# A change to a kernel

A Trainium2 kernel in raw Bass. Each change is traced through the code before it is run; then its result is given, and at the end why.

## The inputs

The reference program's inputs, by name, type and shape:

~~~text
x: float32 [12500, 16]
src: int32 [412500]
dst: int32 [412500]
edge_attr_8: float32 [412500, 8]
edge_weight: float32 [412500]
L0_gnn_W1: float32 [32, 16]
L0_gnn_b1: float32 [32]
L0_gnn_W2: float32 [16, 32]
L0_gnn_b2: float32 [16]
L1_gnn_node_enc_w0: float32 [16, 64]
L1_gnn_node_enc_b0: float32 [64]
L1_gnn_node_enc_w1: float32 [64, 64]
L1_gnn_node_enc_b1: float32 [64]
L1_gnn_node_enc_g: float32 [64]
L1_gnn_node_enc_beta: float32 [64]
L1_gnn_edge_enc_w0: float32 [8, 64]
L1_gnn_edge_enc_b0: float32 [64]
L1_gnn_edge_enc_w1: float32 [64, 64]
L1_gnn_edge_enc_b1: float32 [64]
L1_gnn_edge_enc_g: float32 [64]
L1_gnn_edge_enc_beta: float32 [64]
L1_gnn_edge_blk_w0: float32 [2, 192, 64]
L1_gnn_edge_blk_b0: float32 [2, 64]
L1_gnn_edge_blk_w1: float32 [2, 64, 64]
L1_gnn_edge_blk_b1: float32 [2, 64]
L1_gnn_edge_blk_g: float32 [2, 64]
L1_gnn_edge_blk_beta: float32 [2, 64]
L1_gnn_node_blk_w0: float32 [2, 128, 64]
L1_gnn_node_blk_b0: float32 [2, 64]
L1_gnn_node_blk_w1: float32 [2, 64, 64]
L1_gnn_node_blk_b1: float32 [2, 64]
L1_gnn_node_blk_g: float32 [2, 64]
L1_gnn_node_blk_beta: float32 [2, 64]
L1_gnn_dec_w0: float32 [64, 64]
L1_gnn_dec_b0: float32 [64]
L1_gnn_dec_w1: float32 [64, 16]
L1_gnn_dec_b1: float32 [16]
~~~

## The kernel

This version passes the check below. Parts that the changes do not touch are left out, as marked.

~~~python
import itertools
import concourse.bass as bass
from concourse import mybir
from contextlib import ExitStack
F32, I32, BF16, F16 = mybir.dt.float32, mybir.dt.int32, mybir.dt.bfloat16, mybir.dt.float16
ACT = mybir.ActivationFunctionType
ALU = mybir.AluOpType
AX = mybir.AxisListType
N = 12500
E = 412500
C = 98
NP = 128 * C
G = 8
NIT = 404
NT = NIT * G
NIST = 403
NB = 26
NTP = 128 * NB
NTL = NT - (NB - 1) * 128
TABW = 258
EPS = 1e-5
MAGIC = 1597463007.0
# ... lines 23 to 28 stand in the diff
    with nc.Block() as block:
        for e, go in progs.items():
            {"tensor": block.tensor, "vector": block.vector, "scalar": block.scalar,
             "gpsimd": block.gpsimd, "sync": block.sync}[e](go)
class Mark:
    def __init__(self, sem):
        self.sem, self.base = sem, 0
    def __call__(self, n):
        return self.sem, self.base + n
    def passed(self, n):
        self.base += n
def bc(ap, shape):
    return ap.to_broadcast(shape)
def build(nc, a, out):
    ctx = ExitStack()
    with ctx:
        def sbuf(c, name, shape, dt=F32):
            return c.enter_context(nc.sbuf_tensor(name, shape, dt))
        def dram(name, shape, dt=F32):
            return nc.dram_tensor(name, shape, dt, kind="Internal").ap()
        def mark(name):
# ... lines 50 to 55 stand in the diff
        seg128_d = dram("seg128_d", (128, NT, 128))
        seg48_d = dram("seg48_d", (128, NT, 48))
        seg64_d = dram("seg64_d", (128, NT, 64))
        solo_d = dram("solo_d", (NTP,), BF16)
        xs_d = dram("xs_d", (NP, 16))
        ys_d = dram("ys_d", (NP, 16))
        ta_d = dram("ta_d", (NP, 64))
        tb_d = dram("tb_d", (NP + 128, 192), BF16)
        none_d = dram("none_d", (128, 64))
# ... lines 65 to 67 left out
        ps = [pair[i // 2][:, 512 * (i % 2):512 * (i % 2) + 512] for i in range(6)]
        psw = ctx.enter_context(nc.psum_tensor("psw", [128, 1024], F32))
        ident = sbuf(ctx, "ident", [128, 128])
        iow = sbuf(ctx, "iow", [128, 128])
        iop = sbuf(ctx, "iop", [128, 1])
# ... lines 73 to 113 left out
        NA = sbuf(ctx, "NA", [128, 2, C, 64])
# ... lines 115 to 124 left out
        def newton(eng, y, v, t, m):
# ... lines 126 to 128 left out
            for _ in range(3):
# ... lines 130 to 133 left out
                eng.drain()
                last = eng.scalar_tensor_tensor(out=y, in0=m, scalar=1.5, in1=y, op0=ALU.add, op1=ALU.mult)
# ... lines 136 to 142 stand in the diff
        dnat, wnat = tab[:, :, 0:128].bitcast(I32), tab[:, :, 128:256]
        def tables():
            with ExitStack() as c:
                iowi = sbuf(c, "iowi", [128, 128], I32)
# ... lines 147 to 169 left out
                row = sbuf(c, "row", [1, C + 1])
# ... lines 171 to 175 left out
                own = sbuf(c, "own", [128, 2, NB])
# ... lines 177 to 348 left out
        colT = kept[:, 0:NIT * XP]
        ys = kept[:, NIT * XP:NIT * XP + C * 16].rearrange("p (c f) -> p c f", f=16)
        def weights():
            with ExitStack() as c:
# ... lines 353 to 355 left out
                DC = 7
# ... lines 357 to 361 left out
                xs = ys
                behind = NB * TABW + NB * 64
# ... lines 364 to 369 stand in the diff
                w0t = [sbuf(c, f"w0t{i}", [128, 64]) for i in range(2)]
                bct = [sbuf(c, f"bct{i}", [64, 1]) for i in range(2)]
# ... lines 372 to 375 left out
                SPLITS = [(e_b1[i], b1t[i], 64, 8) for i in range(3)] + [(n_b1[i], b1t[3 + i], 64, 8) for i in range(3)] + [
# ... lines 377 to 379 left out
                d_w, d_wa, d_x, d_dl, d_out = [mark(f"d_{n}") for n in ("w", "wa", "x", "dl", "out2")]
# ... lines 381 to 396 left out
                def sp(eng):
                    eng.dma_start(xf[:, :, :], a["x"].rearrange("(p c) f -> p c f", p=128)).then_inc(d_x.sem, 16)
                    eng.dma_start(dsl, a["dst_s"]).then_inc(d_dl.sem, 16)
                    eng.dma_start(bsl[:, :], a["base_s"].partition_broadcast(128)).then_inc(d_dl.sem, 16)
                    eng.dma_start(srch[:, :], a["src_h"]).then_inc(d_sh.sem, 16)
                    eng.dma_start(colT[:, :].bitcast(I32), a["src_c"]).then_inc(d_sh.sem, 16)
                    eng.dma_start(srcT[:, :], a["src_s"]).then_inc(d_out.sem, 16)
                    eng.dma_start(dl_d.rearrange("(p n) -> p n", p=128), dlb.rearrange("p q e -> p (q e)")).then_inc(d_out.sem, 16)
                    eng.dma_start(solo[:, :], solo_d[0:NT].partition_broadcast(128)).then_inc(d_out.sem, 16)
                    eng.wait_ge(*v_dl(1))
                    eng.dma_start(ew[:, :], a["ew_s"]).then_inc(d_out.sem, 16)
# ... lines 408 to 422 left out
                    for n, (dst, _, _, _) in enumerate(SPLITS):
                        for k in range(3):
                            eng.wait_ge(*v_third(3 * n + k + 1))
# ... lines 426 to 435 stand in the diff
                    for i in range(2):
                        eng.dma_start(gct[i][0:64, :], colv(gsrc[i])).then_inc(d_wa.sem, 16)
                        eng.dma_start(gct[i][64:128, :], colv(gsrc[i])).then_inc(d_wa.sem, 16)
                        eng.dma_start(bct[i][:, :], colv(besrc[i])).then_inc(d_wa.sem, 16)
                    for i in range(3):
                        eng.dma_start(e_g[i], gsrc[i].partition_broadcast(128)).then_inc(d_wa.sem, 16)
                        eng.dma_start(e_be[i][:, :], besrc[i].partition_broadcast(128)).then_inc(d_wa.sem, 16)
                        eng.dma_start(n_g[i][:, :], ngsrc[i].partition_broadcast(128)).then_inc(d_wa.sem, 16)
                        eng.dma_start(n_be[i][:, :], nbsrc[i].partition_broadcast(128)).then_inc(d_wa.sem, 16)
# ... lines 445 to 458 left out
                    eng.dma_start(d_b1[:, :], a["L1_gnn_dec_b1"].partition_broadcast(128)).then_inc(d_wa.sem, 16)
# ... lines 460 to 463 left out
                    eng.dma_start(g_b2[:, :], a["L0_gnn_b2"].partition_broadcast(128)).then_inc(d_wa.sem, 16)
                    eng.wait_ge(*g_blank(1))
                    eng.dma_start(seg48_d.rearrange("w t f -> w (t f)")[:, (NT - 14 * G) * 48:NT * 48].rearrange("w (b e) -> w b e", e=224),
                                  bc(blank[:, :].rearrange("p (o e) -> p o e", o=1), [128, 24, 224])).then_inc(d_blank.sem, 16)
# ... lines 468 to 488 left out
                def degrees(eng, n):
# ... lines 490 to 492 left out
                        node = nodei[:, lo:lo + DC].rearrange("p (c o) -> p c o", o=1)
# ... lines 494 to 511 left out
                def split(eng, n):
                    _, left, W, times = SPLITS[n]
                    for k in range(3):
                        eng.drain()
                        eng.tensor_copy(third[n][k][:, :].rearrange("o (s f) -> o s f", s=times),
                                        bc(left[:, :].rearrange("o (s f) -> o s f", s=1), [1, times, W])).then_inc(v_third.sem, 1)
                        if k < 2:
# ... lines 519 to 526 stand in the diff
                    eng.tensor_scalar(to[:, :], to[:, :], -ROUND, None, ALU.add)
                    eng.drain()
                def centred(eng, i):
                    eng.reduce_sum(mm[i][:, :], w1t[i][:, :], axis=AX.X)
# ... lines 531 to 545 left out
                def dve(eng):
# ... lines 547 to 552 left out
                    eng.memset(d_w0[:, :], 0.0).then_inc(v_zero.sem, 1)
                    eng.memset(d_w1[:, :], 0.0).then_inc(v_zero.sem, 1)
# ... lines 555 to 566 stand in the diff
                            eng.wait_ge(*d_w(16 * N_SP))
                        if 3 <= n < 9:
# ... lines 569 to 598 left out
        def turns(k, d):
            return (NIST - k + d - 1) // d
        def stage(j, off):
            return not isinstance(j, int) or 0 <= j - off < NIST
        def done(eng, sem, j, off):
            v = j - (off - 1)
            if not isinstance(v, int) or v > 0:
                eng.wait_ge(sem.sem, v + sem.base)
        def landed(eng, sems, n, i, b, off):
            d = len(sems)
            gen = i * (8 // d) + (b - off) // d
            if not isinstance(gen, int) or gen >= 0:
                m = sems[(b - off) % d]
                eng.wait_ge(m.sem, (gen + 1) * (16 * n) + m.base)
        def halves(eng, m, j, off, n):
# ... lines 614 to 619 stand in the diff
        def onehot(eng, P, columns, j):
            return eng.tensor_tensor(P[:, :, :], bc(columns.rearrange("p (o e) -> p o e", o=1), [128, G, 128]),
                                     bc(dlT[:, bass.ds(j * G, G)].rearrange("p (s o) -> p s o", o=1), [128, G, 128]),
                                     ALU.is_equal)
        L_BW, L_Z, L_PT, L_PRE = 2, 2, 3, 4
        v_p, p_seg, a_seg, a_h, p_pre, p_x, a_sq, v_ln, v_msg = [
            mark(f"e_{n}") for n in ("vp", "pseg", "aseg", "ah", "ppre", "px", "asq", "vln", "vmsg")]
# ... lines 627 to 632 stand in the diff
        v_ix, s_blank = mark("e_vix"), mark("e_blank")
        s_g, s_z, s_at, s_so, s_ro, s_dl, s_bw = [[mark(f"e_{n}{b}") for b in range(m)]
                                                  for n, m in (("g", 8), ("z", 4), ("at", 2), ("so", 2), ("ro", 2), ("dl", 2), ("bw", 4))]
        def gather_lasts(eng, seg_d, FS):
# ... lines 637 to 639 left out
            for q in range(E):
                eng.indirect_dma_start(
                    out=early[:, q, :], out_offset=None, in_=seg_d.rearrange("w t f -> (w t) f"),
                    in_offset=bass.IndirectOffsetOnAxis(ap=lidx[:, q:q + 1], axis=0)).then_inc(s_last[q // 4].sem, 16)
        def conv_loop(tag, table, blank=False):
            FG, FS, GA = 16, 48, G - XP
            L_GA, L_LN, L_SEG, L_ST = 3, 5, 6, 7
            held = ys[:, :, :]
            seg_rows = seg48_d.rearrange("w t f -> w (t f)")
            with ExitStack() as c:
                def many(name, shape, dt=F32, n=2):
                    return [sbuf(c, f"{tag}_{name}{b}", shape, dt) for b in range(n)]
                columns = ps[4][:, 0:128]
                ix = many("ix", [128, G], I32, n=8)
                gt = many("gt", [128, G, FG], n=8)
# ... lines 655 to 657 left out
                Oh, dl = many("Oh", [128, GN, XP * 128], BF16), many("dl", [128, 2 * XP * 128], F16)
                part = [sbuf(c, f"{tag}_part{k}", [128, GN, FG, GL], BF16) for k in range(3)]
                left = sbuf(c, f"{tag}_left", [128, GN, FG, GL])
                own = sbuf(c, f"{tag}_sel", [128, XP, FG, GL])
# ... lines 662 to 687 left out
                def dve(eng):
# ... lines 689 to 693 left out
                    def chosen(j, k, k8):
                        done(eng, p_u, j, L_LN)
                        for t in range(XP):
                            last = eng.scalar_tensor_tensor(
                                out=own[:, t, :, :], in0=bc(iow[:, 0:GL].rearrange("p (f l) -> p f l", f=1), [128, FG, GL]),
                                scalar=colT[:, bass.ds((j - L_LN) * XP + t, 1)],
                                in1=near_out(k, t).rearrange("p (f l) -> p f l", l=GL), op0=ALU.is_equal, op1=ALU.mult)
                        last.then_inc(v_red.sem, 1)
                        eng.drain()
                        eng.reduce_sum(gt[k8][:, GA:G, :], own[:, :, :, :], axis=AX.X)
                        eng.drain()
# ... lines 705 to 709 left out
                    def step(j, i, b):
# ... lines 711 to 723 left out
                        if stage(j, L_PT):
                            eng.wait_ge(s_dl[h].sem, (i * 2 + t // 4 + 1) * 16 + s_dl[h].base)
                            done(eng, p_u, j, L_PT + 2)
                            expanded(h, t, 0, 4)
                        if stage(j, L_LN):
                            halves(eng, a_part, j, L_LN, 1)
                            eng.tensor_tensor(rest[:, :, :], R[k][:, :, :], Rp[k][:, :, 0, :], ALU.subtract).then_inc(v_rest.sem, 1)
                        if stage(j, L_PT):
                            expanded(h, t, 4, GN).then_inc(v_pt.sem, 1)
                        if stage(j, L_LN):
                            halves(eng, a_part, j, L_LN, 2)
                            eng.tensor_tensor(Rp[k][:, :, 2, :], rest[:, :, :], Rp[k][:, :, 1, :], ALU.subtract).then_inc(v_msg.sem, 1)
                            onehot(eng, P[k], columns, j - L_LN).then_inc(v_p.sem, 1)
                    drive(eng, step, L_LN)
                def table_parts(eng):
                    x = held.rearrange("p (g l) f -> p g f l", l=GL)
                    for n in range(3):
# ... lines 741 to 743 left out
                        if n < 2:
                            for g in range(GN):
                                eng.tensor_tensor(left[:, g, :, :], x[:, g, :, :], part[n][:, g, :, :], ALU.subtract)
                            eng.drain()
                            x = left[:, :, :, :]
                    eng.drain().then_inc(v_tab.sem, 1)
# ... lines 750 to 756 stand in the diff
                    def step(j, i, b):
                        if stage(j, L_LN):
# ... lines 759 to 769 left out
                        if stage(j, L_ST):
# ... lines 771 to 773 left out
                            eng.dma_start(seg_rows[:, bass.ds((j - L_ST) * (G * FS), G * FS)], sg[k][:, :]).then_inc(s_so[k].sem, 16)
# ... lines 775 to 777 left out
                    for k in range(2):
                        eng.wait_ge(*s_so[k](16 * turns(k, 2)))
                def pe(eng):
                    eng.wait_ge(*v_tab(1))
                    def step(j, i, b):
                        if stage(j, L_PRE):
# ... lines 784 to 786 left out
                            for t in range(XP):
                                for g in range(GN):
                                    for n in range(3):
                                        last = eng.matmul(near_out(k, t), Oh[k][:, g, 128 * t:128 * t + 128],
                                                          part[n][:, g, :, :].rearrange("p f l -> p (f l)"),
                                                          start=g == 0 and n == 0 and t % 2 == 0, stop=g == GN - 1 and n == 2,
                                                          skip_group_check=True)
# ... lines 794 to 816 left out
        def block_loop(tag, blk, seg_d):
            enc = blk == 0
            FG, FS = 64, 128 if blk == 0 else 64
            L_GA = 2
            L_BW, L_PT, L_PRE, L_LN, L_SEG = (3, 5, 6, 8, 9) if enc else (2, 3, 4, 6, 8)
            L_ST = L_SUM = L_SEG + 1
# ... lines 823 to 829 left out
            with ExitStack() as c:
                def many(name, shape, dt=F32, n=2):
                    return [sbuf(c, f"{tag}_{name}{b}", shape, dt) for b in range(n)]
# ... lines 833 to 836 left out
                gt = many("gt", [128, G, FG], n=8)
# ... lines 838 to 845 left out
                if enc:
                    sq = [sbuf(c, f"{tag}_sq", [128, G, 64])] * 2
                    rT = many("rT", [128, 512])
                    at = many("at", [16, 512])
                    RB = spare[:, 0:5120].rearrange("p (n s f) -> p n s f", s=G, f=64)
                    he, sqe = spare[:, 5120:5632], spare[:, 5632:6144].rearrange("p (s f) -> p s f", s=G)
                    R = [RB[:, 8 + k, :, :] for k in range(2)]
# ... lines 853 to 858 stand in the diff
                    settle(eng, s_m[0])
                    _, at_ = nc.values_load_multi_w_load_instructions(
                        basei[0:1, bass.ds((j - L_BW) * G + first, 4)], engines=[which], min_val=0, max_val=N * 192,
                        skip_runtime_bounds_check_because="a tile's first dst is a node's number")
                    for t in range(4):
# ... lines 864 to 869 stand in the diff
                            done(eng, v_pt, j, L_DL + 3)
                            settle(eng, s_m[0])
                            eng.dma_start(dl[h][:, :], dl_d[bass.ds((j - L_DL) * (G * 128), 2 * G * 128)].partition_broadcast(128)
                                          ).then_inc(s_dl[h].sem, 16)
                        if stage(j, 0) and enc:
                            done(eng, p_pe, j, 2)
                            settle(eng, s_m[0])
                            eng.dma_start(at[b % 2][:, :], a["attr_t"][bass.ds(j, 1), :, :].rearrange("o p n -> p (o n)")
# ... lines 878 to 883 stand in the diff
                        if stage(j, L_GA):
                            k = (b - L_GA) % 8
# ... lines 886 to 892 stand in the diff
                    drive(eng, step, L_GA)
                    gather_lasts(eng, seg_d, FS)
                def dve(eng):
                    eng.tensor_copy(columns, iow[:, :])
# ... lines 897 to 899 left out
                    if enc:
                        eng.memset(ss[:, :], 1.0)
                        eng.tensor_tensor(e_be[1][:, :], e_be[1][:, :], e_be[0][:, :], ALU.add)
                        eng.drain()
                    else:
# ... lines 905 to 910 stand in the diff
                    def expansion(j, i, b):
                        t = b - L_PT
                        h = (t // 2) % 2
                        done(eng, p_pre, j, L_PT + 2)
                        eng.wait_ge(s_dl[h].sem, (i * 2 + t // 4 + 1) * 16 + s_dl[h].base)
                        eng.tensor_scalar(Pt[t % 2][:, :], dl[h][:, t % 2 * G * 128:(t % 2 + 1) * G * 128], iop[:, 0:1], None,
                                          ALU.is_equal).then_inc(v_pt.sem, 1)
                    def sums_onehot(j, b):
                        done(eng, p_seg, j, L_LN + 2)
# ... lines 920 to 926 stand in the diff
                            done(eng, p_rt, j, L_SUM)
                            landed(eng, s_ro, 1, i, b, L_SUM + 2)
                            eng.scalar_tensor_tensor(out=rT[k][:, :], in0=ps[5][:, :], scalar=gct[1][:, 0:1], in1=zt[(b - L_SUM) % DZ][:, :],
                                                     op0=ALU.mult, op1=ALU.add).then_inc(v_sum.sem, 1)
                        if not enc and stage(j, L_PT):
# ... lines 932 to 937 stand in the diff
                        if stage(j, L_LN):
                            done(eng, a_sq, j, L_LN)
                            eng.reduce_sum(ss[:, 0:G], sq[(b - L_LN) % 2][:, :, :], axis=AX.X)
# ... lines 941 to 959 left out
                def act(eng):
# ... lines 961 to 972 left out
                    def step(j, i, b):
# ... lines 974 to 991 left out
                        if stage(j, L_ST):
# ... lines 993 to 995 left out
                            eng.dma_start(seg_rows[:, bass.ds((j - L_ST) * (G * FS), G * FS)], sg[k][:, :]).then_inc(s_so[k].sem, 16)
# ... lines 997 to 1013 left out
                    for k in range(2):
                        eng.wait_ge(*s_so[k](16 * turns(k, 2)))
                    for k in range(2 if enc else 0):
                        eng.wait_ge(*s_ro[k](16 * turns(k, 2)))
                def pe(eng):
                    def layer(out, h, w, b):
# ... lines 1020 to 1022 left out
                        return eng.matmul(out[:, :], ones67[32 * b:32 * b + 3, :], e_b1[b], start=False, stop=True,
                                          skip_group_check=True)
                    def turned(out, rows):
                        for q in range(4):
# ... lines 1027 to 1032 stand in the diff
                            done(eng, a_h, j, L_LN)
                            done(eng, v_ln, j, LN_X)
# ... lines 1035 to 1041 left out
                            done(eng, v_sum, j, L_SUM)
                            turned(ps[5], RB[:, (b - E_T) % 8, :, :].rearrange("p s f -> p (s f)")).then_inc(p_zt.sem, 1)
# ... lines 1044 to 1050 stand in the diff
                                           ident[:, :], start=q == 0, stop=False, is_transpose=True, skip_group_check=True)
                            landed(eng, s_bw, G, i, b, L_PRE)
                            done(eng, v_pt, j, L_PRE)
# ... lines 1054 to 1057 left out
                            if enc:
                                done(eng, a_zt, j, L_PRE)
                            else:
# ... lines 1061 to 1066 stand in the diff
                            done(eng, v_ln, j, L_SEG)
                            done(eng, a_seg, j, L_SEG + 1)
# ... lines 1069 to 1078 left out
                        if enc and stage(j, E_PRE):
                            landed(eng, s_at, 1, i, b, E_PRE)
                            done(eng, v_lne, j, E_PRE + 2)
                            eng.matmul(pse[(b - E_PRE) % 2][:, :], e_w0[:, :], at[(b - E_PRE) % 2][:, :], start=True, stop=True,
                                       skip_group_check=True).then_inc(p_pe.sem, 1)
                    drive(eng, step, L_SEG)
                in_block(nc, {"gpsimd": pool, "vector": dve, "scalar": act, "tensor": pe, "sync": sp})
                for m in (v_p, p_seg, a_seg, a_h, p_pre, p_x, a_sq, v_ln, v_pt):
                    m.passed(NIST)
                for m in (p_pe, a_he, p_xe, a_sqe, v_lne, p_zt, a_zt, p_rt, v_sum) if enc else ():
# ... lines 1089 to 1095 stand in the diff
                    s_bw[k].passed(16 * G * turns(k, 4))
                for k in range(2):
                    s_so[k].passed(16 * turns(k, 2))
# ... lines 1099 to 1105 left out
        s_first, s_part = [mark(f"s_{n}") for n in ("first", "part")]
# ... lines 1107 to 1109 left out
        class Sums:
            def __init__(self, c, tag, seg_d, FS, agg, runs, scratch=None, ring=None):
# ... lines 1112 to 1117 left out
                else:
                    held = NB * FS
# ... lines 1120 to 1154 left out
            def pe(self, eng):
                FS = self.FS
# ... lines 1157 to 1177 left out
            def dve(self, eng):
                FS = self.FS
# ... lines 1180 to 1186 left out
                def added(n):
                    g, m = LASTS[n]
                    eng.wait_ge(*p_lb(n + 1))
                    for i in range(m):
                        q = g + i
                        w = 128 if q < NB - 1 else NTL
                        last = eng.scalar_tensor_tensor(out=self.first[0:w, q, :], in0=ps[n % 6][0:w, FS * i:FS * i + FS],
# ... lines 1194 to 1202 left out
            def passed(self):
                n = len(LASTS)
                for m, v in ((s_first, 32), (s_part, 16 * N_PART), (v_scan, n), (p_lt, n), (p_lb, n), (v_lb, n)):
                    m.passed(v)
                for m, (_, n) in zip(s_last, LASTS):
                    m.passed(16 * n)
                for m, (_, n) in zip(s_sum, GROUPS):
                    m.passed(16 * n)
# ... lines 1211 to 1245 left out
        def conv1():
            with ExitStack() as c:
                room = sbuf(c, "c1_room", [128, NT])
# ... lines 1249 to 1335 left out
        def node_phase(tag, seg_d, w0, b0, stage_i, edges=None, nxt=None):
            with ExitStack() as c:
                enc, dec = edges is None, nxt is None
                both = edges == 1
                FS = 48 if enc else 128 if both else 64
                def two(name, shape):
                    return [sbuf(c, f"{tag}_{name}{b}", shape) for b in range(2)]
                room = sbuf(c, f"{tag}_room", [128, NT])
# ... lines 1344 to 1355 left out
                own = sbuf(c, f"{tag}_own", [128, C, 16]) if enc else None
# ... lines 1357 to 1394 left out
                def pe(eng):
                    sums.pe(eng)
                    def go(s, n):
                        k, (g, m) = n % 2, GROUPS[n]
                        W = 64 * m
# ... lines 1400 to 1426 left out
                        if s == 3:
# ... lines 1428 to 1432 left out
                            eng.matmul(ps[3 + k][:, 0:W], ones67[32 * stage_i:32 * stage_i + 3, :], b1[:, 0:W], start=False, stop=True,
                                       skip_group_check=True).then_inc(n_mlp.sem, 1)
# ... lines 1435 to 1441 left out
                        if s == 6:
# ... lines 1443 to 1446 left out
                            else:
# ... lines 1448 to 1450 left out
                                for i in range(0, m, 4):
                                    w = 128 * min(4, m - i)
                                    last = eng.matmul(psw[:, 128 * i:128 * i + w], ones3[:, :], bab[nxt][:, 0:w], start=False, stop=True,
                                                      skip_group_check=True)
# ... lines 1455 to 1460 left out
                                                  start=True, stop=True)
                            last.then_inc(n_dec.sem, 1)
# ... lines 1463 to 1468 stand in the diff
                        if s == 0 and not enc:
                            eng.wait_ge(*n_in(n + 1))
# ... lines 1471 to 1509 left out
                def dve(eng):
# ... lines 1511 to 1554 left out
                    def go(s, n):
# ... lines 1556 to 1559 left out
                        elif s == 0 and both:
# ... lines 1561 to 1565 left out
                            eng.tensor_tensor(sv, sv, av[:, :, 0:64], ALU.add)
                            eng.drain()
# ... lines 1568 to 1573 stand in the diff
                            eng.tensor_tensor(sv, sv, av, ALU.add).then_inc(n_in.sem, 1)
                        if s == 4:
# ... lines 1576 to 1581 left out
                            eng.reduce_sum(s8, sq[k][:, 0:m, :], axis=AX.X).then_inc(n_ss.sem, 1)
# ... lines 1583 to 1587 left out
                            eng.tensor_tensor(rv, x8, bc(y8.rearrange("p (c o) -> p c o", o=1), [128, m, 64]), ALU.mult).then_inc(n_rr.sem, 1)
# ... lines 1589 to 1592 left out
                            if enc:
                                eng.tensor_tensor(new, rv, bb, ALU.add).then_inc(n_new.sem, 1)
                            else:
                                eng.tensor_tensor(rv, rv, bb, ALU.add)
                                eng.drain()
                                eng.tensor_tensor(new, nv, rv, ALU.add).then_inc(n_new.sem, 1)
# ... lines 1599 to 1633 left out
def kernel(**inputs):
# ... lines 1635 to 1655 left out
    base, last = dst[0::128], dst[127::128]
# ... lines 1657 to 1678 left out
~~~

## The check

Each version is built for the chip and then run in the instruction-level simulator with its race detector on. The run must end, and the outputs must be finite and agree with the reference within bounds. A version can fail by a data race, a semaphore race, a deadlock, NaN or inf, wrong values, a read of memory that it has not written, or a refusal by the build. The simulator fills memory that was never written with NaN and refuses most reads of bytes that still belong to an earlier tile.

## Change 1, to the kernel above

~~~diff
--- before.py
+++ after.py
@@ -23,6 +23,8 @@
 XP = 3
 GL, GN = 14, 7
 ROUND = 12582912.0
+RL, RN = 7, 14
+PICK, BANK, FIRST = (0, 2, 4), (0, 1, 0), 16
 SLOT_TILE = [(s // 2) + 4 * (s % 2) for s in range(G)]
 TILE_SLOT = [SLOT_TILE.index(t) for t in range(G)]
 def in_block(nc, progs):
@@ -50,6 +52,9 @@
             return Mark(ctx.enter_context(nc.semaphore(name)))
         dl_d = dram("dl_d", (NTP * 128,), BF16)
         hp_d = dram("hp_d", (NIT, XP * 128), F16)
+        hr_d = dram("hr_d", (NIT, XP * 128), F16)
+        cr_d = dram("cr_d", (128, NIT))
+        na_d = dram("na_d", (128, 2 * C * 64))
         gi_d = dram("gi_d", (NP,), I32)
         ti_d = dram("ti_d", (NP,), I32)
         tab_d = dram("tab_d", (NTP, TABW))
@@ -136,7 +141,7 @@
             return last
         def per(ap, n):
             return bc(ap.rearrange("p (q o) -> p q o", o=1), [128, n, 128])
-        room = NA[:, :, :, :].rearrange("p h c f -> p (h c f)")
+        room = room_na = NA[:, :, :, :].rearrange("p h c f -> p (h c f)")
         tab = room[:, 0:NB * TABW].rearrange("p (q e) -> p q e", e=TABW)
         msk = room[:, NB * TABW:NB * TABW + NB * 128].rearrange("p (q e) -> p q e", e=128)
         dlb = room[:, NB * TABW:NB * TABW + NB * 64].bitcast(BF16).rearrange("p (q e) -> p q e", e=128)
@@ -364,6 +369,9 @@
                 srch, rown = [room[:, behind + n * NIT * XP:behind + (n + 1) * NIT * XP] for n in range(2)]
                 srch = srch.bitcast(I32)
                 hpb = room[:, behind + 2 * NIT * XP:behind + 2 * NIT * XP + NIT * XP // 2].bitcast(F16)
+                behind += 2 * NIT * XP + NIT * XP // 2
+                hrb = room[:, behind:behind + NIT * XP // 2].bitcast(F16)
+                crb = room[:, behind + NIT * XP // 2:behind + NIT * XP // 2 + NIT]
                 d_sh, v_hp, v_dl = mark("d_sh"), mark("v_hp"), mark("v_dl")
                 w1t = [sbuf(c, f"w1t{i}", [128, 64]) for i in range(6)]
                 b1t = [sbuf(c, f"b1t{i}", [1, 64]) for i in range(6)]
@@ -426,10 +434,13 @@
                             eng.dma_start(dst[k:k + 1, :], third[n][k][:, :]).then_inc(d_out.sem, 16)
                     eng.wait_ge(*v_hp(1))
                     eng.dma_start(hp_d.rearrange("j e -> (j e)").rearrange("(p n) -> p n", p=128), hpb[:, :]).then_inc(d_out.sem, 16)
+                    eng.wait_ge(*v_hp(3))
+                    eng.dma_start(hr_d.rearrange("j e -> (j e)").rearrange("(p n) -> p n", p=128), hrb[:, :]).then_inc(d_out.sem, 16)
+                    eng.dma_start(cr_d, crb).then_inc(d_out.sem, 16)
                     eng.wait_ge(*v_xs(1))
                     eng.dma_start(xs_d.rearrange("(p c) f -> p (c f)", p=128),
                                   xs[:, :, :].rearrange("p c f -> p (c f)")).then_inc(d_out.sem, 16)
-                    eng.wait_ge(*d_out(16 * (6 + 3 * len(SPLITS))))
+                    eng.wait_ge(*d_out(16 * (8 + 3 * len(SPLITS))))
                     eng.wait_ge(*d_w(16 * N_SP))
                 def act(eng):
                     warm(eng)
@@ -519,8 +530,8 @@
                             eng.drain()
                             eng.tensor_tensor(rest[n][k][:, :], left[:, :], third[n][k][:, 0:W], ALU.subtract)
                             left = rest[n][k]
-                def row_of(eng, to, node):
-                    eng.tensor_scalar(to[:, :], node, 1.0 / GL, -(GL - 1) / (2.0 * GL), ALU.mult, ALU.add)
+                def row_of(eng, to, node, length):
+                    eng.tensor_scalar(to[:, :], node, 1.0 / length, -(length - 1) / (2.0 * length), ALU.mult, ALU.add)
                     eng.drain()
                     eng.tensor_scalar(to[:, :], to[:, :], ROUND, None, ALU.add)
                     eng.drain()
@@ -555,12 +566,20 @@
                     eng.wait_ge(*d_dl(32))
                     eng.tensor_tensor(dlT[:, :], dsl, bsl[:, :], ALU.subtract).then_inc(v_dl.sem, 1)
                     eng.wait_ge(*d_sh(32))
-                    row_of(eng, rown, srch[:, :])
+                    row_of(eng, rown, srch[:, :], GL)
                     eng.tensor_copy(hpb[:, :], rown[:, :]).then_inc(v_hp.sem, 1)
                     eng.drain()
-                    row_of(eng, rown, colT[:, :].bitcast(I32))
+                    row_of(eng, rown, srch[:, :], RL)
+                    eng.tensor_copy(hrb[:, :], rown[:, :]).then_inc(v_hp.sem, 1)
+                    eng.drain()
+                    row_of(eng, rown, colT[:, :].bitcast(I32), GL)
                     eng.scalar_tensor_tensor(out=colT[:, :], in0=rown[:, :], scalar=-float(GL), in1=colT[:, :].bitcast(I32),
                                              op0=ALU.mult, op1=ALU.add)
+                    eng.drain()
+                    own_col = colT.rearrange("p (j t) -> p t j", t=XP)[:, XP - 1, :]
+                    eng.tensor_scalar(crb, own_col, float(RL), -float(RL), ALU.is_ge, ALU.mult)
+                    eng.drain()
+                    eng.tensor_tensor(crb, crb, own_col, ALU.add).then_inc(v_hp.sem, 1)
                     for n in range(C // DC):
                         degrees(eng, n)
                         if n == 3:
@@ -614,6 +633,13 @@
             v = (j - off) * 2 + n
             if not isinstance(v, int) or v > 0:
                 eng.wait_ge(m.sem, v + m.base)
+        def chosen(j, b, off):
+            return stage(j, off) and (b - off) % 8 in PICK and (not isinstance(j, int) or j - off >= FIRST)
+        def chosen_before(i, b, off):
+            return len(PICK) * (i + (b - off) // 8 - FIRST // 8) + PICK.index((b - off) % 8)
+        def counted(eng, m, n, each=1):
+            if not isinstance(n, int) or n > 0:
+                eng.wait_ge(m.sem, n * each + m.base)
         def settle(eng, sem):
             eng.sem_inc(sem, 1)
         iow8 = bc(iow[:, :].rearrange("p (o e) -> p o e", o=1), [128, G, 128])
@@ -627,6 +653,9 @@
         v_pt, p_rt, v_sum = [mark(f"e_{n}") for n in ("vpt", "prt", "vsum")]
         v_r, v_rest, a_part = [mark(f"e_{n}") for n in ("vr", "vrest", "apart")]
         p_u, v_red, v_tab = [mark(f"e_{n}") for n in ("pu", "vred", "vtab")]
+        v_oh, p_near, v_sel, v_near, v_sums, s_kept, s_column, s_row, s_back = [mark(f"e_{n}") for n in (
+            "voh", "pnear", "vsel", "vnear", "vsums", "skept", "scolumn", "srow", "sback")]
+        s_table = [mark(f"e_stable{n}") for n in range(4)]
         p_pe, a_he, p_xe, a_sqe, v_lne, p_zt, a_zt = [
             mark(f"e_{n}") for n in ("ppe", "ahe", "pxe", "asqe", "vlne", "pzt", "azt")]
         s_m = [ctx.enter_context(nc.semaphore(f"e_mark{b}")) for b in range(2)]
@@ -750,7 +779,7 @@
                 def act(eng):
                     warm(eng)
                     if blank:
-                        eng.dma_start(seg64_d[:, NT - 96:NT, :], bc(none_d.rearrange("w (o f) -> w o f", o=1), [128, 96, 64])
+                        eng.dma_start(seg64_d[:, NT - 160:NT, :], bc(none_d.rearrange("w (o f) -> w o f", o=1), [128, 160, 64])
                                       ).then_inc(s_blank.sem, 16)
                         eng.dma_start(seg128_d[:, NT - 128:NT, :].rearrange("w t (h f) -> w (t h) f", f=64),
                                       bc(none_d.rearrange("w (o f) -> w o f", o=1), [128, 256, 64])).then_inc(s_blank.sem, 16)
@@ -853,6 +882,27 @@
                 else:
                     sq, R = many("sq", [128, G, 64]), [r[:, :, :] for r in many("R", [128, G, 64])]
                 wide = 2 * G if enc else G
+                if not enc:
+                    held = RN * RL * 64 // 2
+                    part = [room[:, n * held:n * held + held].bitcast(BF16).rearrange("p (g f l) -> p g f l", g=RN, l=RL) for n in range(3)]
+                    Oh = [room[:, 3 * held + n * RN * 64:3 * held + (n + 1) * RN * 64].bitcast(BF16).rearrange("p (g e) -> p g e", g=RN)
+                          for n in range(2)]
+                    own, left = [room[:, 3 * held + 2 * RN * 64 + n * RL * 64:3 * held + 2 * RN * 64 + (n + 1) * RL * 64]
+                                 .rearrange("p (f l) -> p f l", l=RL) for n in range(2)]
+                    near = [ps[4 + n][:, 0:RL * 64] for n in range(2)]
+                    raw = many("raw", [128, RL, 64], n=4)
+                    row = many("row", [128, 128], F16)
+                    column = sbuf(c, f"{tag}_column", [128, NIT])
+                    iorow, iorun = sbuf(c, f"{tag}_iorow", [128, 1]), sbuf(c, f"{tag}_iorun", [128, RN])
+                def rows_landed(eng, i, b, off):
+                    k, gen = (b - off) % 8, i + (b - off) // 8
+                    if enc or k not in PICK or isinstance(gen, int) and gen < FIRST // 8:
+                        landed(eng, s_g, G, i, b, off)
+                    else:
+                        eng.wait_ge(s_g[k].sem, (gen + 1) * (16 * (G - 1)) + 16 * (FIRST // 8) + s_g[k].base)
+                def same_bank(b, off):
+                    n = PICK.index((b - off) % 8)
+                    return 0 if BANK[n] == BANK[n - 1] else 1
                 def windows(eng, which, j, b, first):
                     k = (b - L_BW) % 4
                     done(eng, p_pre, j, L_BW + 4)
@@ -864,6 +914,21 @@
                         eng.dma_start(Bw[k][:, first + t, :], tb_f[bass.ds(at_[t], 128 * 192)].rearrange("(p f) -> p f", f=192)
                                       ).then_inc(s_bw[k].sem, 16)
                 def sp(eng):
+                    def table_loads(j, i, b):
+                        if isinstance(j, int) and j == 3:
+                            eng.wait_ge(*v_sums(1))
+                            eng.dma_start(na_d, room).then_inc(s_kept.sem, 16)
+                        if isinstance(j, int) and 6 <= j < 6 + RN // 2:
+                            for g in (2 * (j - 6), 2 * (j - 6) + 1):
+                                counted(eng, v_tab, g - 3)
+                                eng.dma_start(raw[g % 4][:, :, :], ta_d.rearrange("(p c) f -> p c f", p=128)[:, g * RL:(g + 1) * RL, :]
+                                              ).then_inc(s_table[g % 4].sem, 16)
+                        if chosen(j, b, -1):
+                            n = chosen_before(i, b, -1)
+                            counted(eng, v_oh, n)
+                            settle(eng, s_m[0])
+                            eng.dma_start(row[BANK[PICK.index((b + 1) % 8)]][:, :].rearrange("p (o e) -> p o e", o=1),
+                                          hr_d[bass.ds(j + 1, 1), (XP - 1) * 128:XP * 128].partition_broadcast(128)).then_inc(s_row.sem, 16)
                     def step(j, i, b):
                         if stage(j, L_DL) and (b - L_DL) % 2 == 0:
                             h = ((b - L_DL) // 2) % 2
@@ -878,6 +943,10 @@
                                           ).then_inc(s_at[b % 2].sem, 16)
                         if stage(j, L_BW):
                             windows(eng, mybir.EngineType.SP, j, b, 0)
+                        if not enc:
+                            table_loads(j, i, b)
+                    if not enc:
+                        eng.dma_start(column[:, :], cr_d).then_inc(s_column.sem, 16)
                     drive(eng, step, L_BW)
                 def pool(eng):
                     def step(j, i, b):
@@ -886,7 +955,7 @@
                             done(eng, v_ix, j, L_GA)
                             done(eng, p_pre, j, L_GA + 8)
                             settle(eng, s_m[1])
-                            for s in range(G):
+                            for s in range(G - 1 if not enc and chosen(j, b, L_GA) else G):
                                 eng.indirect_dma_start(out=gt[k][:, s, :], out_offset=None, in_=ta_d[:, :],
                                                        in_offset=bass.IndirectOffsetOnAxis(ap=ix[k][:, s:s + 1], axis=0),
                                                        ).then_inc(s_g[k].sem, 16)
@@ -905,6 +974,46 @@
                         for k in range(C):
                             eng.scalar_tensor_tensor(out=AG[:, k, :], in0=e_be[2][:, :], scalar=cnt[:, k:k + 1],
                                                      in1=AG[:, k, :], op0=ALU.mult, op1=ALU.add)
+                        eng.drain().then_inc(v_sums.sem, 1)
+                        eng.tensor_scalar(iorow[:, :], iop[:, :], float(RN), None, ALU.mult)
+                        eng.drain()
+                        eng.tensor_scalar(iorun[:, :], iow[:, 0:RN], iorow[:, 0:1], None, ALU.add)
+                    def table_part(g):
+                        x = raw[g % 4][:, :, :].rearrange("p l f -> p f l")
+                        eng.wait_ge(*s_table[g % 4](16 * (g // 4 + 1)))
+                        eng.tensor_copy(part[0][:, g, :, :], x)
+                        eng.drain()
+                        eng.tensor_tensor(left, x, part[0][:, g, :, :], ALU.subtract)
+                        eng.drain()
+                        eng.tensor_copy(part[1][:, g, :, :], left)
+                        eng.drain()
+                        eng.tensor_tensor(part[2][:, g, :, :], left, part[1][:, g, :, :], ALU.subtract).then_inc(v_tab.sem, 1)
+                        eng.drain()
+                    def on_chip(j, i, b):
+                        if isinstance(j, int) and 8 <= j < 8 + RN // 2:
+                            eng.wait_ge(*s_kept(16))
+                            table_part(2 * (j - 8))
+                            table_part(2 * (j - 8) + 1)
+                        if chosen(j, b, 3):
+                            n, k = chosen_before(i, b, 3), (b - 3) % 8
+                            h = BANK[PICK.index(k)]
+                            eng.wait_ge(*s_column(16))
+                            counted(eng, p_near, n + 1)
+                            done(eng, p_pre, j, 3 + 8)
+                            eng.scalar_tensor_tensor(
+                                out=own, in0=bc(iow[:, 0:RL].rearrange("p (f l) -> p f l", f=1), [128, 64, RL]),
+                                scalar=column[:, bass.ds(j - 3, 1)], in1=near[h].rearrange("p (f l) -> p f l", l=RL),
+                                op0=ALU.is_equal, op1=ALU.mult).then_inc(v_sel.sem, 1)
+                            eng.drain()
+                            eng.reduce_sum(gt[k][:, G - 1, :], own, axis=AX.X).then_inc(v_near.sem, 1)
+                        if chosen(j, b, 0):
+                            n = chosen_before(i, b, 0)
+                            h = BANK[PICK.index(b % 8)]
+                            counted(eng, s_row, n + 1, 16)
+                            counted(eng, p_near, n - same_bank(b, 0))
+                            for g in range(RN):
+                                last = eng.tensor_scalar(Oh[h][:, g, :], row[h][:, :], iorun[:, g:g + 1], None, ALU.is_equal)
+                            last.then_inc(v_oh.sem, 1)
                     def scaled(out, x, y):
                         return eng.tensor_tensor(out, x.rearrange("p (s f) -> p s f", s=G),
                                                  bc(y.rearrange("p (s o) -> p s o", o=1), [128, G, 64]), ALU.mult)
@@ -920,7 +1029,7 @@
                         onehot(eng, P[(b - L_LN) % 2], columns, j - L_LN).then_inc(v_p.sem, 1)
                     def step(j, i, b):
                         if stage(j, 0):
-                            landed(eng, s_g, G, i, b, 5)
+                            rows_landed(eng, i, b, 5)
                             eng.tensor_copy(ix[(b + 3) % 8][:, :], srcT[:, bass.ds((j + 3) * G, G)]).then_inc(v_ix.sem, 1)
                         if enc and stage(j, L_SUM):
                             k = (b - L_SUM) % 2
@@ -932,6 +1041,8 @@
                             expansion(j, i, b)
                         if not enc and stage(j, L_LN):
                             sums_onehot(j, b)
+                        if not enc:
+                            on_chip(j, i, b)
                         if enc and stage(j, E_V):
                             done(eng, a_sqe, j, E_V)
                             eng.reduce_sum(ss[:, G:2 * G], sqe, axis=AX.X)
@@ -1027,6 +1138,20 @@
                             last = eng.matmul(out[:, 128 * q:128 * q + 128], rows[:, 128 * q:128 * q + 128], ident[:, :],
                                               start=q == 0, stop=q == 3, is_transpose=True, skip_group_check=True)
                         return last
+                    def products(h, first, end):
+                        for g, n in itertools.product(range(first, end), range(3)):
+                            last = eng.matmul(near[h], Oh[h][:, g, :], part[n][:, g, :, :].rearrange("p f l -> p (f l)"),
+                                              start=g == 0 and n == 0, stop=g == RN - 1 and n == 2, skip_group_check=True)
+                        return last
+                    def on_chip(j, i, b):
+                        if chosen(j, b, 2):
+                            products(BANK[PICK.index((b - 2) % 8)], RN // 2, RN).then_inc(p_near.sem, 1)
+                        if chosen(j, b, 1):
+                            n = chosen_before(i, b, 1)
+                            eng.wait_ge(*v_tab(RN))
+                            counted(eng, v_oh, n + 1)
+                            counted(eng, v_sel, n - same_bank(b, 1))
+                            products(BANK[PICK.index((b - 1) % 8)], 0, RN // 2)
                     def step(j, i, b):
                         if stage(j, L_LN):
                             k = (b - L_LN) % 2
@@ -1044,7 +1169,9 @@
                         if stage(j, L_PRE):
                             k = (b - L_PRE) % 2
                             done(eng, a_h, j, PRE_X)
-                            landed(eng, s_g, G, i, b, L_PRE)
+                            rows_landed(eng, i, b, L_PRE)
+                            if not enc and chosen(j, b, L_PRE):
+                                counted(eng, v_near, chosen_before(i, b, L_PRE) + 1)
                             rows = gt[(b - L_PRE) % 8][:, :, :].rearrange("p s f -> p (s f)")
                             for q in range(4):
                                 eng.matmul(pre[k][:, 128 * q:128 * q + 128], rows[:, 128 * q:128 * q + 128],
@@ -1061,6 +1188,8 @@
                                 landed(eng, s_z, 1, i, b, L_PRE)
                             eng.matmul(pre[k][:, :], zw[blk][:, :], zt[(b - L_PRE) % DZ][:, :],
                                        start=False, stop=True, skip_group_check=True).then_inc(p_pre.sem, 1)
+                        if not enc:
+                            on_chip(j, i, b)
                         if stage(j, L_SEG):
                             k = (b - L_SEG) % 2
                             done(eng, v_p, j, L_SEG)
@@ -1089,7 +1218,7 @@
                     m.passed(NIST)
                 v_ix.passed(NIST + 3)
                 for k in range(8):
-                    s_g[k].passed(16 * G * turns(k, 8))
+                    s_g[k].passed(16 * G * turns(k, 8) - (0 if enc or k not in PICK else 16 * (turns(k, 8) - FIRST // 8)))
                 for k in range(0 if enc else DZ):
                     s_z[k].passed(16 * turns(k, DZ))
                 for k in range(4):
@@ -1463,6 +1592,9 @@
                     rounds(ORDER, BEHIND, go)
                 def act(eng):
                     warm(eng)
+                    if dec:
+                        eng.wait_ge(*s_first(32))
+                        eng.dma_start(room_na, na_d).then_inc(s_back.sem, 16)
                     def go(s, n):
                         k, (g, m) = n % 2, GROUPS[n]
                         W = 64 * m
@@ -1568,6 +1700,7 @@
                             eng.tensor_tensor(sv, sv, av[:, :, 64:128], ALU.add).then_inc(n_in.sem, 1)
                         elif s == 0:
                             av, sv = agg[:, g:g + m, :], AG[:, g:g + m, :]
+                            eng.wait_ge(*s_back(16))
                             eng.wait_ge(*landed_group(n))
                             eng.tensor_tensor(av, av, bc(e_g[edges].rearrange("p (o f) -> p o f", o=1), [128, m, 64]), ALU.mult)
                             eng.drain()
~~~

### Trace

1. Inventory, in diff order.
- Constants: RL=7, RN=14, PICK, BANK, FIRST=16.
- DRAM: hr_d, cr_d, na_d. Alias: room_na.
- weights: hrb and crb in room, `row_of` with a length, v_hp up to 3, d_out count 6 to 8.
- Helpers: chosen, chosen_before, counted. New marks, s_table[4].
- conv_loop: blank of seg64_d widened from 96 to 160 tiles.
- block_loop when not enc: part, Oh, own and left in room; near in ps[4] and ps[5]; raw, row, column, iorow, iorun.
- sp loads. pool issues 7 gathers for chosen tiles. dve and pe get on_chip. s_g.passed changes.
- node_phase: act restores NA, dve waits s_back.

2. Does room hold the new weights views? NA has 2*98*64 = 12544 words. behind starts at 6708+1664 = 8372. Adding 2424+606 gives 11402. hrb ends at 12008 and crb at 12412, so both are inside. Whether another weights temporary uses the last words is in left-out lines.

3. Are hrb and crb right? node/7 - 3/7 lies within 3/7 of the row number, so rounding gives the row. The largest is below 1792, exact in F16. The rown copy is followed by a drain before the next `row_of`. colT is node mod 14 after its STT and a drain. crb is (x>=7)*-7, then plus x, with a drain between, so it is node mod 7. v_hp rises to 1, 2, 3. sp waits 3 before both stores. Two stores were added and d_out goes 6 to 8.

4. Block views in room: three parts at 3136 words end at 9408, Oh ends at 11200, own and left end at 12096, below 12544. A part holds 6272 bf16 = 14*64*7. The product is [128,128] by [128,448] into 448 fp32, one bank.

5. Is NA overwritten before it is saved? dve updates AG, then `eng.drain().then_inc(v_sums.sem, 1)`. sp at j=3 waits v_sums(1) and stores room to na_d. dve at j=8 waits s_kept(16) before table_part. Oh and own are first written at j=16 and j=19, on the same engine behind that wait. Other users of NA inside this loop are not printed.

6. Table loads. sp j=6 loads g=0,1; j=7 g=2,3; j=8 g=4 needs v_tab 1 and g=5 needs 2. dve at j=8 makes parts 0 and 1 from s_table[0], s_table[1] at 16. sp j=12 loads 12,13; dve j=14 converts them. Raw slot g%4 was last used by g-4, covered by v_tab >= g-3, so each s_table semaphore has one DMA in flight. Can sp at j=8 starve dve at j=8? Its `windows` call is issued before table_loads, and dve at 8 needs p_pre of tile 3, whose windows sp issued at step 5. No cycle.

7. v_tab is shared with conv_loop. A missing `passed` there would let waits through early. That line is left out; pe there waits v_tab(1) and conv_loop takes a tag and a blank default, so it seems built for repeated calls. The new marks have no `passed`, but the non-enc branch hardcodes e_be[2] and serves one block only, as far as printed.

8. Selection at the static/dynamic edge. `drive` is not printed. The static tests reach j=14, so a dynamic start at j=16 is the natural case. Then at i=2, b=0, offset 4 gives k=4, tile 12, which the dynamic test calls chosen though it got 8 gathers. rows_landed has gen=1: 2*112+32 = 256 = 2*128, exact. v_near target is 3*(2-1-2)+2+1 = 0, harmless. Offset 5 at b=1 gives the same 256. For pool offset 2, b=0 and 1 give k=6,7; for dve offset 3, b=0..2 give 5,6,7: no false selection. At gen=2 the target is 3*112+32 = 368 = 256+112.

9. Row buffers. Tile 16 is loaded by sp at j=15, n=0. Tile 18 at j=17, n=1, waits v_oh 1, which dve gives at step 16. dve waited s_row 16n before that increment, so only one row DMA is in flight on s_row. The Trainium skill's page on DMA warns that two DMAs in flight on one semaphore confuse the count; the v_oh wait keeps that out.

10. Oh and near reuse. Banks go 0,1,0,0,1,0. Pick 0 follows pick 4 in the same bank: same_bank 0, so n completions are required. Pick 2 needs n-1, last bank-1 user is n-3. Pick 4 needs n-1, last bank-0 user is n-2. The same arithmetic holds for v_sel before the first products. pe runs g 0..6 at offset 1, g 7..13 at offset 2; p_near is on the last matmul, so dve's read at offset 3 is after completion. No second group opens in that bank meanwhile: tile 4 starts at 5, tile 0 is selected at 3.

11. Could columns share ps[4] in block_loop? start=True and writes of 448 columns would hit it. In conv_loop columns is ps[4][:, 0:128]; block_loop's own definition is left out, as are pre and seg's banks. This stays open. Per the Trainium skill's PSUM page, dve reads against pe writes in one bank collide, so it would matter.

12. gt slot 7. dve waits `done(eng, p_pre, j, 3 + 8)`, p_pre >= j-10, so tile j-11, the previous user, has been consumed. pool skips slot 7 only for chosen tiles. pe waits v_near of count n+1 before the transposes. pe at step j needs dve at j-1 (v_near, v_oh, v_pt); dve at j needs pe at j-1 (p_near). Acyclic.

13. Does the value match? Conv slot GA+t equals 5+t, so slot 7 is t=2 = XP-1, matching hr_d columns 256:384 and own_col. iorun is 14p+g, raw column g*7+l, node 98p+7g+l. Three bf16 parts sum to fp32. A one-hot product over all ta_d rows needs padding rows finite; the writer of ta_d is not printed, though its shape covers NP.

14. Same-engine hazards: own and reduce have a drain; iorow has one; iorun is first read at tile 16, after the drains of table_part. Two SBUF inputs start at partition 0. Pointer scalars are fp32.

15. Ends. turns(0,8)=51, turns(2,8)=51, turns(4,8)=50; skipped gathers are turns-2 each, as s_g.passed subtracts.

16. Restore. act loads room_na after s_first(32), dve waits s_back(16) before AG. act takes the sum after n_in. The blank grows only in range; its count stays 16 per DMA.

17. Space grows by 4*1792 + 2*256 + 1616 and small tiles, about 9.4 KB; the total cannot be formed.

18. Weighing: every printed protocol closes. The riskiest new access is overwriting NA under part and Oh, closed by `eng.wait_ge(*s_kept(16))` and `eng.wait_ge(*s_back(16))`. Open items are the bank of columns, unseen NA users and space. The forecast is a pass.

Verdict before the run: it passes the check (chance of passing: 75 in 100).

### Result

The version passed the check. It also gave the right result on a Trainium2 chip.

## Why change 1 passed

A near version failed with a semaphore race:

~~~text
SemaphoreRace: DVE (I-22202) waits for semaphore $154 e_stable >= 16, which can be met by SP (I-26662) (incremented it to 16) and also by SP (I-26688) (incremented it to 64): on hardware the wait may pass after either.
~~~

From that version to this one:

~~~diff
--- before.py
+++ after.py
@@ -654,6 +654,7 @@
         v_r, v_rest, a_part = [mark(f"e_{n}") for n in ("vr", "vrest", "apart")]
         p_u, v_red, v_tab = [mark(f"e_{n}") for n in ("pu", "vred", "vtab")]
-        v_oh, p_near, v_sel, v_near, v_sums, s_kept, s_table, s_column, s_row, s_back = [mark(f"e_{n}") for n in (
-            "voh", "pnear", "vsel", "vnear", "vsums", "skept", "stable", "scolumn", "srow", "sback")]
+        v_oh, p_near, v_sel, v_near, v_sums, s_kept, s_column, s_row, s_back = [mark(f"e_{n}") for n in (
+            "voh", "pnear", "vsel", "vnear", "vsums", "skept", "scolumn", "srow", "sback")]
+        s_table = [mark(f"e_stable{n}") for n in range(4)]
         p_pe, a_he, p_xe, a_sqe, v_lne, p_zt, a_zt = [
             mark(f"e_{n}") for n in ("ppe", "ahe", "pxe", "asqe", "vlne", "pzt", "azt")]
@@ -779,5 +780,5 @@
                     warm(eng)
                     if blank:
-                        eng.dma_start(seg64_d[:, NT - 96:NT, :], bc(none_d.rearrange("w (o f) -> w o f", o=1), [128, 96, 64])
+                        eng.dma_start(seg64_d[:, NT - 160:NT, :], bc(none_d.rearrange("w (o f) -> w o f", o=1), [128, 160, 64])
                                       ).then_inc(s_blank.sem, 16)
                         eng.dma_start(seg128_d[:, NT - 128:NT, :].rearrange("w t (h f) -> w (t h) f", f=64),
@@ -922,5 +923,5 @@
                                 counted(eng, v_tab, g - 3)
                                 eng.dma_start(raw[g % 4][:, :, :], ta_d.rearrange("(p c) f -> p c f", p=128)[:, g * RL:(g + 1) * RL, :]
-                                              ).then_inc(s_table.sem, 16)
+                                              ).then_inc(s_table[g % 4].sem, 16)
                         if chosen(j, b, -1):
                             n = chosen_before(i, b, -1)
@@ -980,5 +981,5 @@
                     def table_part(g):
                         x = raw[g % 4][:, :, :].rearrange("p l f -> p f l")
-                        eng.wait_ge(*s_table(16 * (g + 1)))
+                        eng.wait_ge(*s_table[g % 4](16 * (g // 4 + 1)))
                         eng.tensor_copy(part[0][:, g, :, :], x)
                         eng.drain()
~~~

The riskiest point is the first `table_part`. SP issues the loads of g = 0 to 3 with no wait on DVE's use of an earlier load, because `counted(eng, v_tab, g - 3)` emits nothing for g of 3 or less. Four DMAs can therefore be in flight together.

In this version each adds 16 to its own semaphore, `s_table[g % 4]`, and DVE waits for `16 * (g // 4 + 1)` on that one. The next load on the same semaphore, g + 4, waits for `v_tab` to reach g + 1. DVE raises it only after its own wait on load g has passed. So only one DMA can meet each wait.

The near version put all loads on one `s_table` and waited for `16 * (g + 1)`. Its message names DVE's wait for 16, met by the SP increment to 16 or by the one to 64. Four loads of 16 make 64, so the pair is likely g = 0 and g = 3; the message gives no g. The diff also widens the blank of `seg64_d` from 96 to 160 tiles; that line does not touch `e_stable` and plays no part in this message.

The rule is in the message and in the Trainium skill's page on DMA: two DMAs in flight must not share a semaphore on which a wait counts only one of them, since each is split over engines that finish independently and a later DMA's increments can fill an earlier one's count. That page reports stale data from such sharing on trn2; the near version on a chip: not run.

The trace in hindsight. The forecast was right. Step 6 decided it: it ran the loads by hand and found one DMA in flight per `s_table` semaphore, because g + 4 waits for `v_tab` of g + 1. Step 9 applied the same rule to `s_row`.

Step 7 (the `v_tab` base), step 8 (where the dynamic loop starts), step 11 (the bank of `columns`), step 13 (the writer of `ta_d`) and step 17 (space) rested on left-out lines or a guess. The build settles that the space suffices. The simulator's pass settles those doubts for its own rules, and the chip run gave the right result. Step 18 ranked the overwrite of NA as riskiest, while the near run shows the table loads were where it broke.

To carry over. When a change issues several DMAs ahead of their consumer, count how many can be in flight on each semaphore. If loads that can be in flight together share one, its intermediate thresholds do not name a load; check for one semaphore per buffer slot and a wait that holds back the slot's next load.
